# A change to a kernel

A Trainium2 kernel in Tile. Each change is traced through the code before it is run; then its result is given, and at the end why.

## The reference

~~~python
import numpy as np
import jax
import jax.numpy as jnp
def _softmax(x, axis=-1):
    return jax.nn.softmax(x, axis=axis)
def _gelu(x):
    return jax.nn.gelu(x, approximate=True)
def _silu(x):
    return jax.nn.silu(x)
def _sigmoid(x):
    return jax.nn.sigmoid(x)
def _layernorm(x, axis=-1, eps=1e-05):
    m = jnp.mean(x, axis=axis, keepdims=True)
    v = jnp.var(x, axis=axis, keepdims=True)
    return (x - m) / jnp.sqrt(v + eps)
def _scatter_add(tgt, idx, src, axis=0):
    return tgt.at[idx].add(src)
def _segment_sum(src, seg, n):
    return jax.ops.segment_sum(src, seg, n)
kernel_name = 'mk_adaln_d1_jaxref_r4_66d669'
def setup_inputs(seed: int=0):
    np.random.seed(seed)
    _w = jnp.asarray
    def _L0_attn_setup():
        import jax, jax.numpy as jnp
        import numpy as np
        H = 16
        E = 256
        D = E // H
        M = 256
        EPS = 1e-12
        key = jax.random.key(seed)
        ks = jax.random.split(key, 12)
        s = 0.02
        B, S = (8, 256)
        return {'hidden_states': jax.random.normal(ks[0], (B, S, E), jnp.float32), 'Wq': jax.random.normal(ks[1], (E, E), jnp.float32) * s, 'bq': jnp.zeros((E,), jnp.float32), 'Wk': jax.random.normal(ks[2], (E, E), jnp.float32) * s, 'bk': jnp.zeros((E,), jnp.float32), 'Wv': jax.random.normal(ks[3], (E, E), jnp.float32) * s, 'bv': jnp.zeros((E,), jnp.float32), 'dist_emb': jax.random.normal(ks[4], (2 * M - 1, D), jnp.float32) * s, 'Wo': jax.random.normal(ks[5], (E, E), jnp.float32) * s, 'bo': jnp.zeros((E,), jnp.float32), 'ln_gamma': jnp.ones((E,), jnp.float32), 'ln_beta': jnp.zeros((E,), jnp.float32)}
    _L0_attn_in = _L0_attn_setup()
    def _L0_ffn_setup():
        import jax, jax.numpy as jnp
        import numpy as np
        B, T, D_IN, D_OUT = (4, 512, 256, 256)
        N_EXPERTS, N_ACTIVE = (8, 2)
        key = jax.random.key(seed)
        k1, k2, k3, k4, k5 = jax.random.split(key, 5)
        s_in = 1.0 / np.sqrt(D_IN)
        x = jax.random.normal(k1, (B, T, D_IN), dtype=jnp.float32)
        w_router = jax.random.uniform(k2, (N_EXPERTS, D_IN), jnp.float32, -s_in, s_in)
        b_router = jax.random.uniform(k3, (N_EXPERTS,), jnp.float32, -s_in, s_in)
        w_experts = jax.random.uniform(k4, (N_EXPERTS, D_OUT, D_IN), jnp.float32, -s_in, s_in)
        b_experts = jax.random.uniform(k5, (N_EXPERTS, D_OUT), jnp.float32, -s_in, s_in)
        return {'x': x, 'w_router': w_router, 'b_router': b_router, 'w_experts': w_experts, 'b_experts': b_experts}
    _L0_ffn_in = _L0_ffn_setup()
    _L0_c = _w((lambda *s: np.random.randn(*s).astype(np.float32) * 0.05)(16, 256))
    _L0_wmod = _w((lambda *s: np.random.randn(*s).astype(np.float32) * 0.05)(256, 6 * 256) * 256 ** (-0.5))
    _d = {'L0_attn_hidden_states': _L0_attn_in['hidden_states'], 'L0_attn_Wq': _L0_attn_in['Wq'], 'L0_attn_bq': _L0_attn_in['bq'], 'L0_attn_Wk': _L0_attn_in['Wk'], 'L0_attn_bk': _L0_attn_in['bk'], 'L0_attn_Wv': _L0_attn_in['Wv'], 'L0_attn_bv': _L0_attn_in['bv'], 'L0_attn_dist_emb': _L0_attn_in['dist_emb'], 'L0_attn_Wo': _L0_attn_in['Wo'], 'L0_attn_bo': _L0_attn_in['bo'], 'L0_attn_ln_gamma': _L0_attn_in['ln_gamma'], 'L0_attn_ln_beta': _L0_attn_in['ln_beta'], 'L0_ffn_w_router': _L0_ffn_in['w_router'], 'L0_ffn_b_router': _L0_ffn_in['b_router'], 'L0_ffn_w_experts': _L0_ffn_in['w_experts'], 'L0_ffn_b_experts': _L0_ffn_in['b_experts'], 'L0_c': _L0_c, 'L0_wmod': _L0_wmod}
    _x0 = _d['L0_attn_hidden_states']
    _d['L0_attn_hidden_states'] = jax.random.normal(jax.random.fold_in(jax.random.key(seed), 1), (16, 512, 256), dtype=_x0.dtype)
    del _x0
    return _d
def reference(L0_attn_hidden_states, L0_attn_Wq, L0_attn_bq, L0_attn_Wk, L0_attn_bk, L0_attn_Wv, L0_attn_bv, L0_attn_dist_emb, L0_attn_Wo, L0_attn_bo, L0_attn_ln_gamma, L0_attn_ln_beta, L0_ffn_w_router, L0_ffn_b_router, L0_ffn_w_experts, L0_ffn_b_experts, L0_c, L0_wmod):
    def _L0_attn_ref(hidden_states, Wq, bq, Wk, bk, Wv, bv, dist_emb, Wo, bo, ln_gamma, ln_beta):
        import jax, jax.numpy as jnp
        import numpy as np
        H = 16
        E = 256
        D = E // H
        M = 256
        EPS = 1e-12
        B, S, _ = hidden_states.shape
        def heads(x):
            return x.reshape(B, S, H, D).transpose(0, 2, 1, 3)
        q = heads(hidden_states @ Wq + bq)
        k = heads(hidden_states @ Wk + bk)
        v = heads(hidden_states @ Wv + bv)
        scores = jnp.einsum('bhqd,bhkd->bhqk', q, k)
        pos_l = jnp.arange(S)[:, None]
        pos_r = jnp.arange(S)[None, :]
        dist_idx = pos_l - pos_r + M - 1
        pos_emb = dist_emb[dist_idx]
        rel_q = jnp.einsum('bhld,lrd->bhlr', q, pos_emb)
        rel_k = jnp.einsum('bhrd,lrd->bhlr', k, pos_emb)
        scores = (scores + rel_q + rel_k) / jnp.sqrt(jnp.asarray(D, scores.dtype))
        probs = jax.nn.softmax(scores, axis=-1)
        ctx = jnp.einsum('bhqk,bhkd->bhqd', probs, v)
        ctx = ctx.transpose(0, 2, 1, 3).reshape(B, S, E)
        h = ctx @ Wo + bo + hidden_states
        mu = jnp.mean(h, axis=-1, keepdims=True)
        var = jnp.mean(jnp.square(h - mu), axis=-1, keepdims=True)
        out = (h - mu) * jax.lax.rsqrt(var + EPS) * ln_gamma + ln_beta
        return out
    def _L0_ffn_ref(x, w_router, b_router, w_experts, b_experts):
        import jax, jax.numpy as jnp
        import numpy as np
        B, T, D_IN, D_OUT = (4, 512, 256, 256)
        N_EXPERTS, N_ACTIVE = (8, 2)
        gamma = jax.nn.softmax(jnp.einsum('btd,ed->bte', x, w_router) + b_router, axis=-1)
        _, expert_ids = jax.lax.top_k(gamma, N_ACTIVE)
        mask = (expert_ids[..., None] == jnp.arange(N_EXPERTS)).any(axis=-2)
        y_all = jnp.einsum('btd,eod->bteo', x, w_experts) + b_experts
        y = jnp.einsum('bte,bteo->bto', mask.astype(x.dtype), y_all)
        return y
    x = L0_attn_hidden_states
    mod = (_silu(L0_c) @ L0_wmod).reshape(L0_c.shape[0], 6, 1, -1)
    sa, ca, ga, sb, cb, gb = (mod[:, 0], mod[:, 1], mod[:, 2], mod[:, 3], mod[:, 4], mod[:, 5])
    ga = (2 * (ga >= 0) - 1) * jnp.maximum(jnp.abs(ga), 0.25)
    gb = (2 * (gb >= 0) - 1) * jnp.maximum(jnp.abs(gb), 0.25)
    h = _layernorm(x, axis=-1) * (1 + ca) + sa
    x = x + ga * _L0_attn_ref(h, L0_attn_Wq, L0_attn_bq, L0_attn_Wk, L0_attn_bk, L0_attn_Wv, L0_attn_bv, L0_attn_dist_emb, L0_attn_Wo, L0_attn_bo, L0_attn_ln_gamma, L0_attn_ln_beta)
    h = _layernorm(x, axis=-1) * (1 + cb) + sb
    x = x + gb * _L0_ffn_ref(h, L0_ffn_w_router, L0_ffn_b_router, L0_ffn_w_experts, L0_ffn_b_experts)
    return x
_drawn_inputs = setup_inputs
def setup_inputs(seed=0):
    import zlib
    import numpy as np
    out = dict(_drawn_inputs(seed))
    spreads = {'L0_attn_bq': (0.0, 0.8),
     'L0_attn_bk': (0.0, 2.0),
     'L0_attn_bv': (0.0, 0.38),
     'L0_attn_bo': (0.0, 0.308),
     'L0_attn_ln_gamma': (1.0, 0.2),
     'L0_attn_ln_beta': (0.0, 0.1)}
    factors = {'L0_attn_Wq': 8.0,
     'L0_attn_Wk': 8.0,
     'L0_attn_Wv': 7.136,
     'L0_attn_dist_emb': 8.0,
     'L0_attn_Wo': 3.45,
     'L0_ffn_b_experts': 4.674}
    for name, (base, spread) in spreads.items():
        noise = np.random.default_rng([zlib.crc32(name.encode()), seed]).standard_normal(out[name].shape)
        drawn = base * np.exp(spread * noise) if base else spread * noise
        out[name] = jnp.asarray(drawn.astype(out[name].dtype))
    for name, factor in factors.items():
        out[name] = (out[name] * factor).astype(out[name].dtype)
    return out
~~~

## The kernel

This version passes the check below. Parts that the changes do not touch are left out, as marked.

~~~python
from contextlib import ExitStack
import concourse.bass as bass
import concourse.tile as tile
from concourse import mybir
from concourse.masks import make_identity
from concourse._compat import with_exitstack
F32 = mybir.dt.float32
U32 = mybir.dt.uint32
AF = mybir.ActivationFunctionType
ALU = mybir.AluOpType
AX = mybir.AxisListType
PSUM = bass.MemoryType.PSUM
DRAM = bass.MemoryType.DRAM
P = 128
E = 256
S = 512
H = 16
D = 16
NX = 8
EPS_ADA = 1e-5
EPS_ATT = 1e-12
NP = 64
HB = 8
LQ = 64
RK = 128
VW = 17
@with_exitstack
def adaln_attention_moe_kernel(
    ctx: ExitStack,
    tc: tile.TileContext,
    x: bass.AP,
    wq: bass.AP,
    bq: bass.AP,
    wk: bass.AP,
    bk: bass.AP,
    wv: bass.AP,
    bv: bass.AP,
    dist_t: bass.AP,
    dist_rt: bass.AP,
    wo: bass.AP,
    bo: bass.AP,
    gamma: bass.AP,
    beta: bass.AP,
    wr_t: bass.AP,
    br: bass.AP,
    we_t: bass.AP,
    be: bass.AP,
    c: bass.AP,
    wmod: bass.AP,
    out: bass.AP,
):
    nc = tc.nc
    NB = x.shape[0]
    NL = S // P
    NE = E // P
    PE_ENGINES = {
        mybir.EngineType.PE, mybir.EngineType.DVE, mybir.EngineType.Activation,
        mybir.EngineType.Pool, mybir.EngineType.SP,
    }
    const = ctx.enter_context(tc.tile_pool(name="const", bufs=1))
    dram = ctx.enter_context(tc.tile_pool(name="dram", bufs=1, space=DRAM))
    ident = const.tile([P, P], F32, name="ident")
    make_identity(nc, ident)
    par = const.tile([P, 2], F32, name="par")
    mhalf = const.tile([P, NL], F32, name="mhalf")
    nc.gpsimd.memset(mhalf, -0.5)
    modT = const.tile([P, 4, NE, NB], F32, name="modT")
    t_f = const.tile([P, 2, 2 * S], F32, name="t_f")
    t_r = const.tile([P, 2, 2 * S], F32, name="t_r")
# ... lines 70 to 76 stand in the diff
    h_d = [dram.tile([P, NE, S], F32, tag=f"h_{b}", name=f"h_d{b}") for b in range(NB)]
    v_d = [dram.tile([P, NL, H * VW + 16], F32, tag=f"v_{b}", name=f"v_d{b}") for b in range(NB)]
    e_d = {
        (kind, s): dram.tile([8, 2, P, 4, P], F32, tag=f"e{kind}{s}", name=f"e{kind}_d{s}")
        for kind in "qk"
        for s in range(2)
    }
    rel_d = [dram.tile([P, P, S], F32, tag=f"rel_{n}", name=f"rel_d{n}") for n in range(8)]
    with tc.tile_pool(name="setup", bufs=1) as su, tc.tile_pool(
        name="setup_ps", bufs=2, space=PSUM
    ) as sups:
        for cc in range(NE):
            for pa in range(2):
                for t in range(4):
                    row = cc * P + t * 32 + pa * D
                    nc.sync.dma_start(
                        out=wo_sb[pa * 64 + t * D : pa * 64 + (t + 1) * D, cc, :],
                        in_=wo[row : row + D, :],
                    )
        m8 = su.tile([P, 8], F32, name="m8")
        nc.gpsimd.memset(m8, 1.0)
        nc.gpsimd.affine_select(
            out=m8, in_=m8, compare_op=ALU.is_ge, fill=0.0,
            base=0, pattern=[[-16, 8]], channel_multiplier=1,
        )
        nc.gpsimd.affine_select(
            out=m8, in_=m8, compare_op=ALU.is_ge, fill=0.0,
            base=15, pattern=[[16, 8]], channel_multiplier=-1,
        )
        nc.vector.tensor_reduce(
            par, m8.rearrange("p (t a) -> p a t", a=2), AX.X, ALU.add
        )
        c_sb = su.tile([NB, E], F32, name="c_sb")
        nc.sync.dma_start(out=c_sb, in_=c)
        wm = su.tile([P, NE, 6 * E], F32, name="wm")
        nc.scalar.dma_start(out=wm, in_=wmod.rearrange("(kc p) n -> p kc n", p=P))
        gb_in = su.tile([NB, 2, E], F32, name="gb_in")
        nc.sync.dma_start(out=gb_in[:, 0, :], in_=gamma.partition_broadcast(NB))
        nc.sync.dma_start(out=gb_in[:, 1, :], in_=beta.partition_broadcast(NB))
        ext = su.tile([D, 2 * S], F32, name="ext")
        nc.sync.dma_start(out=ext[:, 0:256], in_=dist_t[:, 255:511])
        nc.sync.dma_start(out=ext[:, 256:767], in_=dist_t)
        nc.vector.tensor_copy(ext[:, 767:1024], ext[:, 766:767].to_broadcast([D, 257]))
        rev = su.tile([D, 2 * S], F32, name="rev")
        nc.scalar.dma_start(out=rev[:, 256:767], in_=dist_rt)
        nc.scalar.dma_start(out=rev[:, 767:1023], in_=dist_rt[:, 0:256])
        nc.vector.tensor_copy(rev[:, 0:256], rev[:, 256:257].to_broadcast([D, 256]))
        nc.gpsimd.memset(t_f, 0.0)
        nc.vector.memset(t_r, 0.0)
        for t in range(4):
            for i in range(2):
                rows = slice(32 * t + 16 * i, 32 * t + 16 * i + 16)
                nc.sync.dma_start(out=t_f[rows, i, i : 2 * S], in_=ext[:, 0 : 2 * S - i])
                nc.scalar.dma_start(
                    out=t_r[rows, i, i : 2 * S - 1], in_=rev[:, 0 : 2 * S - 1 - i]
                )
        sc = su.tile([NB, E], F32, name="sc")
        nc.scalar.activation(sc, c_sb, AF.Exp, scale=-1.0)
        nc.vector.tensor_scalar(sc, sc, 1.0, None, ALU.add)
        nc.vector.reciprocal(sc, sc)
        nc.vector.tensor_tensor(sc, sc, c_sb, ALU.mult)
        scT = su.tile([P, NE, NB], F32, name="scT")
        for cc in range(NE):
            pt = sups.tile([P, NB], F32, tag="sps", name=f"scT_{cc}")
            nc.tensor.transpose(pt, sc[:, cc * P : (cc + 1) * P], ident[:NB, :NB])
            nc.vector.tensor_copy(scT[:, cc, :], pt)
        pm = sups.tile([P, 4, NE, NB], F32, tag="sps", name="pm")
        for k, kind in enumerate((0, 1, 3, 4)):
            for cc in range(NE):
                col = kind * E + cc * P
# ... lines 147 to 152 left out
        for k in (1, 3):
            nc.vector.tensor_scalar(modT[:, k], modT[:, k], 1.0, None, ALU.add)
        pg = sups.tile([NB, 2, E], F32, tag="sps", name="pg")
        for k, kind in enumerate((2, 5)):
            for kc in range(NE):
                nc.tensor.matmul(
                    pg[:, k, :], scT[:, kc, :], wm[:, kc, kind * E : (kind + 1) * E],
                    start=(kc == 0), stop=(kc == NE - 1),
                )
        gates = su.tile([NB, 2, E], F32, name="gates")
        nc.vector.tensor_copy(gates, pg)
        sign = su.tile([NB, 2, E], F32, name="sign")
        nc.vector.tensor_scalar(sign, gates, 0.0, 2.0, ALU.is_ge, ALU.mult)
        nc.vector.tensor_scalar(sign, sign, -1.0, None, ALU.add)
        mag = su.tile([NB, 2, E], F32, name="mag")
        nc.vector.scalar_tensor_tensor(mag, gates, -1.0, gates, ALU.mult, ALU.max)
        nc.vector.tensor_scalar(mag, mag, 0.25, None, ALU.max)
        nc.vector.tensor_tensor(gates, mag, sign, ALU.mult)
        gm = su.tile([NB, 3, E], F32, name="gm")
        nc.vector.tensor_tensor(gm[:, 0, :], gates[:, 0, :], gb_in[:, 0, :], ALU.mult)
        nc.vector.tensor_tensor(gm[:, 1, :], gates[:, 0, :], gb_in[:, 1, :], ALU.mult)
        nc.vector.tensor_copy(gm[:, 2, :], gates[:, 1, :])
        nc.sync.dma_start(out=gates_d, in_=gm)
    ctx.enter_context(tc.manual_schedule(engines=PE_ENGINES))
    ps = ctx.enter_context(tc.tile_pool(name="ps", bufs=7, space=PSUM))
    ps_c = ctx.enter_context(tc.tile_pool(name="ps_c", bufs=1, space=PSUM))
    rblk = ctx.enter_context(tc.tile_pool(name="rblk", bufs=2))
    stp = ctx.enter_context(tc.tile_pool(name="stp", bufs=5))
    def bank(name):
        return ps.tile([P, S], F32, tag="g", name=name)
    class Rel:
        def __init__(self):
            self.qe = {}
            self.ke = {}
            self.r = {}
        @staticmethod
        def at(n):
            s, m = n // 32, n % 32
            return s, m // 8, m % 8 // 2, m % 2
        def wants(self, n):
            s, lb, rb, lh = self.at(n)
            w = []
            if rb == 0:
                w += [("q", s, lb * 2 + lh, g) for g in range(2)]
            if lh == 0:
                w += [("k", s, rb * 2 + g // 2, g % 2) for g in range(4)]
            return w
        def load(self, w):
            kind, s, o, g = w
            e = stp.tile([P, 4, P], F32, tag=f"{kind}e", name=f"{kind}e_{s}_{o}_{g}")
            nc.sync.dma_start(out=e, in_=e_d[kind, s][o, g])
            (self.qe if kind == "q" else self.ke)[(o, g)] = e
        def q_set(self, n, g):
            s, lb, rb, lh = self.at(n)
            if g == 0:
                self.r[n] = rblk.tile([P, LQ, RK], F32, tag="r", name=f"r_{n}")
            e = self.qe[(lb * 2 + lh, g // 2)]
# ... lines 210 to 216 stand in the diff
                        e[32 * t : 32 * t + 32, (g % 2) * 2 + a, :],
# ... lines 218 to 228 stand in the diff
            bs = [bank(f"pk_{n}_{g}_{t}") for t in range(4)]
            for a in range(4):
                for t in range(4):
                    rp = rb * RK + 32 * g + 8 * t + 2 * a
                    m0 = S - 1 + lb * P + lh * LQ - rp
                    nc.tensor.matmul(
                        bs[t][:, a * 128 : (a + 1) * 128],
                        e[32 * t : 32 * t + 32, a, :],
                        t_f[32 * t : 32 * t + 32, :, m0 : m0 + LQ],
                        start=True, stop=True,
                    )
            for t in range(4):
                o = 32 * g + 8 * t
                dst = self.r[n][:, :, o : o + 8]
                nc.vector.tensor_tensor(
                    dst, bs[t].rearrange("p (r l) -> p l r", r=8), dst, ALU.add
                )
        def store(self, n):
            s, lb, rb, lh = self.at(n)
            nc.scalar.dma_start(
                out=rel_d[s * 4 + lb][
                    :, lh * LQ : (lh + 1) * LQ, rb * RK : (rb + 1) * RK
                ],
                in_=self.r.pop(n),
            )
# ... lines 254 to 261 stand in the diff
            nc.sync.dma_start(out=w_sb[name], in_=w.rearrange("(kc p) n -> p kc n", p=P))
        bcol = pcon.tile([P, 3, NE], F32, name="bcol")
        for n, bias in enumerate((bq, bk, bo)):
# ... lines 265 to 272 stand in the diff
            mv = p2.tile([P, NL, 2], F32, tag="mv", name=f"mv_{b}")
            for lb in range(NL):
                nc.vector.bn_stats(stats[:, lb, :], xt[:, lb, :])
                nc.vector.bn_aggr(mv[:, lb, :], stats[:, lb, :])
            rstd = p2.tile([P, NL], F32, tag="rstd", name=f"rstd_{b}")
            sqrt_inv(rstd, mv[:, :, 1], EPS_ADA)
            for lb in range(NL):
                nc.vector.tensor_scalar(
# ... lines 281 to 287 stand in the diff
                for lb in range(NL):
                    nc.tensor.transpose(
                        pt[:, lb * P : (lb + 1) * P], xt[:, lb, cc * P : (cc + 1) * P], ident
                    )
                nc.scalar.activation(
# ... lines 293 to 305 stand in the diff
                for cc in range(NE):
                    pp = bank(f"{name}p_{b}_{cc}")
                    for kc in range(NE):
                        nc.tensor.matmul(
                            pp, w_sb[name][:, kc, cc * P : (cc + 1) * P], hT[:, kc, :],
                            start=(kc == 0), stop=(kc == NE - 1),
                        )
                    nc.scalar.activation(
                        te[:, cc, :], pp, AF.Identity, bias=bcol[:, n, cc : cc + 1]
                    )
                    nc.sync.dma_start(
                        out=dst[bb * H + cc * 8 : bb * H + cc * 8 + 8].rearrange(
                            "h d l -> (h d) l"
# ... lines 319 to 325 stand in the diff
                pp = bank(f"vp_{b}_{rb}")
                for kc in range(NE):
                    nc.tensor.matmul(
                        pp[:, 0:E], hT[:, kc, rb * P : (rb + 1) * P], w_sb["wv"][:, kc, :],
                        start=(kc == 0), stop=(kc == NE - 1),
                    )
                nc.vector.tensor_tensor(
                    v[:, rb, 0 : H * VW].rearrange("p (h d) -> p h d", d=VW)[:, :, 0:D],
                    pp[:, 0:E].rearrange("p (h d) -> p h d", d=D),
# ... lines 335 to 357 stand in the diff
                        nc.tensor.transpose(
                            pt[:, j * P : (j + 1) * P],
# ... lines 360 to 374 stand in the diff
            for g in range(4):
# ... lines 376 to 406 stand in the diff
    u3 = ctx.enter_context(tc.tile_pool(name="u3", bufs=3))
    we_sb = fcon.tile([P, NE, NX * E], F32, name="we_sb")
    nc.sync.dma_start(out=we_sb, in_=we_t.rearrange("(kc p) n -> p kc n", p=P))
    wr_sb = fcon.tile([P, NE, NX], F32, name="wr_sb")
    nc.sync.dma_start(out=wr_sb, in_=wr_t.rearrange("(kc p) n -> p kc n", p=P))
    be_sb = fcon.tile([NX, E], F32, name="be_sb")
    nc.sync.dma_start(out=be_sb, in_=be)
    br_b = fcon.tile([P, NX], F32, name="br_b")
    nc.sync.dma_start(out=br_b, in_=br.partition_broadcast(P))
    iota8 = fcon.tile([P, NX], F32, name="iota8")
    nc.gpsimd.iota(
        iota8, pattern=[[1, NX]], base=0, channel_multiplier=0,
        allow_small_or_imprecise_dtypes=True,
    )
    def place(u):
        s, lb, bb = u // 32, u % 32 // 8, u % 8
        return s, lb, bb, s * HB + bb
    units = {}
    def load_scores(u, g):
        s, lb, bb, b = place(u)
        h0 = bb * H + (g // 2) * 8 + g % 2
        st = sp.tile([P, 4, S], F32, tag="s", name=f"s_{u}_{g}")
        nc.sync.dma_start(
            out=st, in_=rel_d[s * 4 + lb][h0 : h0 + 7 : 2].rearrange("h l r -> l h r")
        )
        units[u]["s", g] = st
    def load_k(u, cc):
        s, lb, bb, b = place(u)
        kt = kp.tile([P, S], F32, tag="k", name=f"k_{u}_{cc}")
        nc.sync.dma_start(
            out=kt,
            in_=k_d[s][bb * H + cc * 8 : bb * H + cc * 8 + 8].rearrange("h d l -> (h d) l"),
        )
        units[u]["k", cc] = kt
    def load_q(u):
        s, lb, bb, b = place(u)
        lcols = slice(lb * P, (lb + 1) * P)
        qs = u1.tile([P, NE, P], F32, tag="qs", name=f"qs_{u}")
        for cc in range(NE):
            nc.sync.dma_start(
                out=qs[:, cc, :],
                in_=q_d[s][bb * H + cc * 8 : bb * H + cc * 8 + 8, :, lcols].rearrange(
# ... lines 449 to 454 stand in the diff
        units[u]["q"] = qm
    def load_rest(u):
        s, lb, bb, b = place(u)
        lcols = slice(lb * P, (lb + 1) * P)
        v = u2.tile([P, NL, H * VW + 16], F32, tag="v", name=f"vu_{u}")
        nc.sync.dma_start(out=v, in_=v_d[b])
        units[u]["v"] = v
    def load_tail(u):
        s, lb, bb, b = place(u)
        lcols = slice(lb * P, (lb + 1) * P)
        hb = u1.tile([P, NE, P], F32, tag="hb", name=f"hbu_{u}")
        nc.sync.dma_start(out=hb, in_=h_d[b][:, :, lcols])
        xt = u1.tile([P, E], F32, tag="x", name=f"xu_{u}")
        nc.sync.dma_start(out=xt, in_=x[b, lcols, :])
        gt = u1.tile([P, 2, E], F32, tag="gt", name=f"gt_{u}")
        nc.sync.dma_start(out=gt, in_=gates_d[b, 0:2].partition_broadcast(P))
        gf = u2.tile([P, E], F32, tag="gf", name=f"gf_{u}")
        nc.sync.dma_start(out=gf, in_=gates_d[b, 2].partition_broadcast(P))
        units[u].update(h=hb, x=xt, g=gt, gf=gf)
    def content(u, g):
        t_ = units[u]
        cc, pa = g // 2, g % 2
        bs = [bank(f"qk_{u}_{g}_{t}") for t in range(4)]
        for t in range(4):
            rows = slice(32 * t, 32 * t + 32)
            nc.tensor.matmul(
                bs[t], t_["q"][rows, pa, cc, :], t_["k", cc][rows, :], start=True, stop=True
            )
        mx = u3.tile([P, 4], F32, tag="mx", name=f"mx_{u}_{g}")
        st = t_["s", g]
        for t in range(4):
            nc.vector.tensor_tensor_reduce(
                st[:, t, :], bs[t], st[:, t, :], 0.25, -3.0e38, ALU.add, ALU.max,
                mx[:, t : t + 1],
            )
        nc.vector.tensor_scalar(mx, mx, -1.0, None, ALU.mult)
        t_["m", g] = mx
    def exps(u, g, ts):
        t_ = units[u]
        for t in ts:
            nc.scalar.activation(
                t_["s", g][:, t, :], t_["s", g][:, t, :], AF.Exp, bias=t_["m", g][:, t : t + 1]
            )
    def turn(u, g, t, on_act):
        t_ = units[u]
        pt = bank(f"pt_{u}_{g}_{t}")
        for rb in range(NL):
            cols = slice(rb * P, (rb + 1) * P)
            nc.tensor.transpose(pt[:, cols], t_["s", g][:, t, cols], ident)
        pT = tp.tile([P, S], F32, tag="pT", name=f"pT_{u}_{g}_{t}")
        if on_act:
            nc.scalar.copy(pT, pt)
        else:
            nc.vector.tensor_copy(pT, pt)
        t_["p", g, t] = pT
    def context(u, g):
        t_ = units[u]
# ... lines 512 to 514 left out
        pTs = [t_.pop(("p", g, t)) for t in range(4)]
        for rb in range(NL):
            for t in range(4):
                h = (g // 2) * 8 + 2 * t + g % 2
                nc.tensor.matmul(
                    pc[32 * t : 32 * t + 32, g, :],
                    t_["v"][:, rb, h * VW : h * VW + 32],
                    pTs[t][:, rb * P : (rb + 1) * P],
                    start=(rb == 0), stop=(rb == NL - 1), tile_position=(0, 32 * t),
                )
        if g == 3:
            cT = u1.tile([P, 4, P], F32, tag="cT", name=f"cT_{u}")
            nc.scalar.copy(cT, pc)
            t_["cT"] = cT
    def back(u):
        t_ = units[u]
# ... lines 531 to 533 left out
                pcl[:, 4 * g : 4 * g + 4, :].rearrange("p h d -> p (h d)"), t_["cT"][:, g, :],
                ident,
            )
        rsum = u2.tile([P, H], F32, tag="rsum", name=f"rsum_{u}")
        nc.vector.reciprocal(rsum, pcl[:, :, D])
        cx = u1.tile([P, H, D], F32, tag="cx", name=f"cx_{u}")
        nc.vector.tensor_tensor(
            cx, pcl[:, :, 0:D], rsum.unsqueeze(2).to_broadcast([P, H, D]), ALU.mult
        )
        t_["cx"] = cx.rearrange("p h d -> p (h d)")
    def contextT(u):
        t_ = units[u]
        pct = bank(f"pct_{u}")
        for cc in range(NE):
            cols = slice(cc * P, (cc + 1) * P)
            nc.tensor.transpose(pct[:, cols], t_["cx"][:, cols], ident)
        cxT = u1.tile([P, NE, P], F32, tag="cxT", name=f"cxT_{u}")
        nc.scalar.copy(cxT.rearrange("p c l -> p (c l)"), pct[:, 0:E])
        t_["cxT"] = cxT
    def project(u):
        t_ = units[u]
        ph = bank(f"ph_{u}")[:, 0:E]
        for cc in range(NE):
            cols = slice(cc * P, (cc + 1) * P)
            nc.tensor.matmul(
                ph[:, cols], t_["h"][:, cc, :], ident, start=True, stop=False,
                is_transpose=True,
            )
            for kc in range(NE):
                nc.tensor.matmul(
                    ph[:, cols], t_["cxT"][:, kc, :], wo_sb[:, kc, cols],
                    start=False, stop=(kc == NE - 1),
                )
        stats = u2.tile([P, 6], F32, tag="stats", name=f"stats2_{u}")
        mv = u2.tile([P, 2], F32, tag="mv", name=f"mv2_{u}")
        nc.vector.bn_stats(stats, ph)
        nc.vector.bn_aggr(mv, stats)
        rstd = u2.tile([P, 1], F32, tag="rstd", name=f"rstd2_{u}")
        sqrt_inv(rstd, mv[:, 1:2], EPS_ATT)
        t_["ln"] = (ph, mv, rstd)
    def residual(u):
        t_ = units[u]
        ph, mv, rstd = t_.pop("ln")
        x2 = u2.tile([P, E], F32, tag="x2", name=f"x2_{u}")
        nc.vector.tensor_scalar(x2, ph, mv[:, 0:1], rstd, ALU.subtract, ALU.mult)
        nc.gpsimd.tensor_tensor(x2, x2, t_["g"][:, 0, :], ALU.mult)
        nc.gpsimd.tensor_tensor(x2, x2, t_["g"][:, 1, :], ALU.add)
        nc.gpsimd.tensor_tensor(x2, x2, t_["x"], ALU.add)
        t_["x2"] = x2
    def norm2(u):
        t_ = units[u]
        stats = u2.tile([P, 6], F32, tag="stats", name=f"stats3_{u}")
        mv = u2.tile([P, 2], F32, tag="mv", name=f"mv3_{u}")
        nc.vector.bn_stats(stats, t_["x2"])
        nc.vector.bn_aggr(mv, stats)
# ... lines 589 to 595 stand in the diff
        b = place(u)[3]
        pt = bank(f"fpt_{u}")
        hT = u2.tile([P, NE, P], F32, tag="hT", name=f"fhT_{u}")
        for cc in range(NE):
            cols = slice(cc * P, (cc + 1) * P)
            nc.tensor.transpose(pt[:, cols], t_["xn"][:, cols], ident)
        for cc in range(NE):
            nc.scalar.activation(
                hT[:, cc, :], pt[:, cc * P : (cc + 1) * P], AF.Identity,
                bias=modT[:, 2, cc, b : b + 1], scale=modT[:, 3, cc, b : b + 1],
            )
        t_["hT"] = hT
    def route(u):
        t_ = units[u]
        pl = bank(f"fpl_{u}")[:, 0:NX]
        for kc in range(NE):
            nc.tensor.matmul(
                pl, t_["hT"][:, kc, :], wr_sb[:, kc, :], start=(kc == 0), stop=(kc == NE - 1)
            )
        lg = u2.tile([P, NX], F32, tag="lg", name=f"flg_{u}")
        nc.vector.tensor_tensor(lg, pl, br_b, ALU.add)
        top = u2.tile([P, 8], F32, tag="top", name=f"ftop_{u}")
        nc.vector.max(out=top, in_=lg)
        idx = u2.tile([P, 8], U32, tag="idx", name=f"fidx_{u}")
        nc.vector.max_index(out=idx, in_max=top, in_values=lg)
        idf = u2.tile([P, 2], F32, tag="idf", name=f"fidf_{u}")
        nc.vector.tensor_copy(idf, idx[:, 0:2])
        first = u2.tile([P, NX], F32, tag="first", name=f"ffirst_{u}")
        nc.vector.tensor_scalar(first, iota8, idf[:, 0:1], None, ALU.is_equal)
        mask = u2.tile([P, NX], F32, tag="mask", name=f"fmask_{u}")
        nc.vector.scalar_tensor_tensor(
            mask, iota8, idf[:, 1:2], first, ALU.is_equal, ALU.add
        )
        t_["mask"] = mask
    def mask_t(u):
        t_ = units[u]
        pmt = bank(f"fpmt_{u}")[0:NX, 0:P]
        nc.tensor.transpose(pmt, t_["mask"], ident)
        maskT = u1.tile([NX, P], F32, tag="maskT", name=f"fmaskT_{u}")
        nc.scalar.copy(maskT, pmt)
        t_["maskT"] = maskT
    def bias(u):
        t_ = units[u]
        pb = bank(f"fpb_{u}")[:, 0:E]
        nc.tensor.matmul(pb, t_["maskT"], be_sb, start=True, stop=True)
        y = u2.tile([P, E], F32, tag="y", name=f"fy_{u}")
        nc.scalar.copy(y, pb)
        t_["y"] = y
    def experts(u, pr):
        t_ = units[u]
        py = bank(f"fpy_{u}_{pr}")
        for kc in range(NE):
            nc.tensor.matmul(
                py, t_["hT"][:, kc, :], we_sb[:, kc, pr * 2 * E : (pr + 1) * 2 * E],
                start=(kc == 0), stop=(kc == NE - 1),
            )
        for j in range(2):
            e = 2 * pr + j
            nc.vector.scalar_tensor_tensor(
                t_["y"], py[:, j * E : (j + 1) * E], t_["mask"][:, e : e + 1], t_["y"],
# ... lines 656 to 666 stand in the diff
    for u in range(NP):
        z = 16 * u
# ... lines 669 to 710 stand in the diff
    import numpy as np
    import concourse.bacc as bacc
    from concourse.bass_utils import run_bass_kernel_spmd
    a = {k: np.asarray(v) for k, v in inputs.items()}
    dist_t = a["L0_attn_dist_emb"].T
    experts_t = a["L0_ffn_w_experts"].transpose(2, 0, 1)
    layout = [
        ("x", a["L0_attn_hidden_states"]),
        ("wq", a["L0_attn_Wq"]),
        ("bq", a["L0_attn_bq"]),
        ("wk", a["L0_attn_Wk"]),
        ("bk", a["L0_attn_bk"]),
        ("wv", a["L0_attn_Wv"]),
        ("bv", a["L0_attn_bv"]),
        ("dist_t", dist_t),
        ("dist_rt", dist_t[:, ::-1]),
        ("wo", a["L0_attn_Wo"]),
        ("bo", a["L0_attn_bo"]),
        ("gamma", a["L0_attn_ln_gamma"]),
        ("beta", a["L0_attn_ln_beta"]),
        ("wr_t", a["L0_ffn_w_router"].T),
        ("br", a["L0_ffn_b_router"]),
        ("we_t", experts_t.reshape(experts_t.shape[0], -1)),
        ("be", a["L0_ffn_b_experts"]),
        ("c", a["L0_c"]),
        ("wmod", a["L0_wmod"]),
    ]
    nc = bacc.Bacc("TRN2", target_bir_lowering=False, num_devices=1)
    arrays, args = {}, []
    for name, v in layout:
        v = np.ascontiguousarray(v)
        arrays[f"in_{name}"] = v
        args.append(
            nc.dram_tensor(
                f"in_{name}", v.shape, mybir.dt.from_np(v.dtype), kind="ExternalInput"
            ).ap()
        )
    shape = a["L0_attn_hidden_states"].shape
    args.append(nc.dram_tensor("out_x", shape, F32, kind="ExternalOutput").ap())
    with tile.TileContext(nc) as tc:
        adaln_attention_moe_kernel(tc, *args)
    r = run_bass_kernel_spmd(nc, [arrays], core_ids=[0])
    return r.results[0]["out_x"]
~~~

## The check

Each version is built for the chip and then run in the instruction-level simulator with its race detector on. The run must end, and the outputs must be finite and agree with the reference within bounds. A version can fail by a data race, a semaphore race, a deadlock, NaN or inf, wrong values, a read of memory that it has not written, or a refusal by the build. The simulator fills memory that was never written with NaN and refuses most reads of bytes that still belong to an earlier tile. Tile gives a tile its slot at its first write; tiles of one tag take their slots in the order in which the code first writes them, while other ready work may be reordered; a deadlock over slots is found when the kernel is built. The race detector takes semaphore waits and drains, with what follows from them, as order. Queue order serves between TensorE's matmuls and transposes, except in the row-tile case below; on another engine it does not order a compute instruction's write after an earlier compute instruction's read, whatever the distance. It also counts as data races, when nothing orders them, two engines on one PSUM bank and 32-partition quadrant, reads included; two matmuls from different row tiles of one tiling mode into one bank and quadrant; and two Pool instructions in which different Q7 cores both read or both write the same 16 partitions, the cores being counted from each operand's start partition. A wait on an engine's compute instruction covers its earlier compute instructions. Most reads of SBUF or PSUM bytes last written under another tensor's name are refused, padding included.

## Change 1, to the kernel above

~~~diff
--- before.py
+++ after.py
@@ -70,7 +70,7 @@
     wo_sb = const.tile([P, NE, E], F32, name="wo_sb")
     gates_d = dram.tile([NB, 3, E], F32, name="gates_d")
     def sqrt_inv(dst, var, eps):
-        nc.gpsimd.tensor_scalar(dst, var, eps, None, ALU.add)
+        nc.vector.tensor_scalar(dst, var, eps, None, ALU.add)
         nc.gpsimd.tensor_tensor(dst, dst, mhalf[:, : dst.shape[1]], ALU.pow)
     q_d = [dram.tile([P, D, S], F32, tag=f"q_{s}", name=f"q_d{s}") for s in range(2)]
     k_d = [dram.tile([P, D, S], F32, tag=f"k_{s}", name=f"k_d{s}") for s in range(2)]
@@ -210,7 +210,7 @@
             bs = [bank(f"pq_{n}_{g}_{t}") for t in range(4)]
             for a in range(2):
                 for t in range(4):
-                    lp = lb * P + lh * LQ + 16 * g + 4 * t + 2 * a
+                    lp = lb * P + lh * LQ + 16 * g + 8 * a + 2 * t
                     m0 = S - 1 - lp + rb * RK
                     nc.tensor.matmul(
                         bs[t][:, a * 256 : (a + 1) * 256],
@@ -218,11 +218,11 @@
                         t_r[32 * t : 32 * t + 32, :, m0 : m0 + RK],
                         start=True, stop=True,
                     )
+            dst = self.r[n][:, 16 * g : 16 * g + 16, :].rearrange(
+                "p (a t i) r -> p t a (i r)", a=2, t=4
+            )
             for t in range(4):
-                o = 16 * g + 4 * t
-                nc.scalar.copy(
-                    self.r[n][:, o : o + 4, :].rearrange("p l r -> p (l r)"), bs[t]
-                )
+                nc.scalar.copy(dst[:, t], bs[t].rearrange("p (a c) -> p a c", a=2))
         def k_set(self, n, g):
             s, lb, rb, lh = self.at(n)
             e = self.ke[(rb * 2 + g // 2, g % 2)]
@@ -254,8 +254,8 @@
     rel = Rel()
     with ExitStack() as pro:
         pcon = pro.enter_context(tc.tile_pool(name="pcon", bufs=1))
-        p1 = pro.enter_context(tc.tile_pool(name="p1", bufs=1))
         p2 = pro.enter_context(tc.tile_pool(name="p2", bufs=2))
+        p3 = pro.enter_context(tc.tile_pool(name="p3", bufs=3))
         w_sb = {}
         for name, w in (("wq", wq), ("wk", wk), ("wv", wv)):
             w_sb[name] = pcon.tile([P, NE, E], F32, tag=name, name=f"{name}_sb")
@@ -265,8 +265,8 @@
             nc.sync.dma_start(out=bcol[:, n, :], in_=bias.rearrange("(cc p) -> p cc", p=P))
         bv_b = pcon.tile([P, E], F32, name="bv_b")
         nc.sync.dma_start(out=bv_b, in_=bv.partition_broadcast(P))
-        def prepare(b):
-            s, bb = b // HB, b % HB
+        xts = {}
+        def normalize(b):
             xt = p2.tile([P, NL, E], F32, tag="xt", name=f"xt_{b}")
             nc.sync.dma_start(out=xt, in_=x[b].rearrange("(lb p) e -> p lb e", p=P))
             stats = p2.tile([P, NL, 6], F32, tag="stats", name=f"stats_{b}")
@@ -281,7 +281,10 @@
                     xt[:, lb, :], xt[:, lb, :], mv[:, lb, 0:1], rstd[:, lb : lb + 1],
                     ALU.subtract, ALU.mult,
                 )
-            yield
+            xts[b] = xt
+        def prepare(b):
+            s, bb = b // HB, b % HB
+            xt = xts.pop(b)
             hT = p2.tile([P, NE, S], F32, tag="hT", name=f"hT_{b}")
             for cc in range(NE):
                 pt = bank(f"hTp_{b}_{cc}")
@@ -293,13 +296,15 @@
                     hT[:, cc, :], pt, AF.Identity,
                     bias=modT[:, 0, cc, b : b + 1], scale=modT[:, 1, cc, b : b + 1],
                 )
+            if b + 1 < NB:
+                normalize(b + 1)
+            yield
             hb = p2.tile([P, NE, S], F32, tag="hb", name=f"hb_{b}")
             for cc in range(NE):
                 nc.gpsimd.tensor_scalar(
                     hb[:, cc, :], hT[:, cc, :], bcol[:, 2, cc : cc + 1], None, ALU.add
                 )
             nc.sync.dma_start(out=h_d[b], in_=hb)
-            yield
             for n, name in enumerate(("wq", "wk")):
                 te = p2.tile([P, NE, S], F32, tag=f"{name}e", name=f"{name}e_{b}")
                 dst = (q_d, k_d)[n][s]
@@ -319,7 +324,7 @@
                         ),
                         in_=te[:, cc, :],
                     )
-                yield
+                    yield
             v = p2.tile([P, NL, H * VW + 16], F32, tag="v", name=f"v_{b}")
             nc.gpsimd.memset(v, 1.0)
             for rb in range(NL):
@@ -335,23 +340,39 @@
                     bv_b.rearrange("p (h d) -> p h d", d=D),
                     ALU.add,
                 )
+                if rb % 2 == 1:
+                    yield
             nc.sync.dma_start(out=v_d[b], in_=v)
+        def stationary(s):
+            jobs = [("q", 0), ("q", 1)] + [("k", o) for o in range(8)]
+            jobs += [("q", o) for o in range(2, 8)]
+            raws = []
+            def load():
+                if jobs:
+                    kind, o = jobs.pop(0)
+                    raw = p3.tile([P, D, 64], F32, tag="raw", name=f"raw_{kind}{s}_{o}")
+                    src = (q_d if kind == "q" else k_d)[s]
+                    nc.sync.dma_start(out=raw, in_=src[:, :, o * 64 : (o + 1) * 64])
+                    raws.append((kind, o, raw))
+            load()
+            load()
             yield
-        def stationary(s, kind):
-            src = (q_d if kind == "q" else k_d)[s]
-            for o in range(8):
-                raw = p2.tile([P, D, 64], F32, tag="raw", name=f"raw_{kind}{s}_{o}")
-                nc.sync.dma_start(out=raw, in_=src[:, :, o * 64 : (o + 1) * 64])
+            while raws:
+                kind, o, raw = raws.pop(0)
+                load()
                 rot = p2.tile([P, 8, 8, D], F32, tag="rot", name=f"rot_{kind}{s}_{o}")
                 if kind == "q":
-                    v = raw.rearrange("p d (g t a i) -> p g a t i d", g=4, t=4, a=2)
+                    nc.vector.tensor_copy(
+                        rot.rearrange("p j m d -> p (j m) d"),
+                        raw.rearrange("p d l -> p l d"),
+                    )
                 else:
                     v = raw.rearrange("p d (g t a i) -> p g a t i d", g=2, t=4, a=4)
-                for j in range(8):
-                    n = v.shape[2]
-                    nc.gpsimd.tensor_copy(
-                        rot[:, j].rearrange("p (t i) d -> p t i d", i=2), v[:, j // n, j % n]
-                    )
+                    for j in range(8):
+                        nc.vector.tensor_copy(
+                            rot[:, j].rearrange("p (t i) d -> p t i d", i=2),
+                            v[:, j // 4, j % 4],
+                        )
                 for g in range(2):
                     pt = bank(f"ep_{kind}{s}_{o}_{g}")
                     for j in range(4):
@@ -360,15 +381,12 @@
                             rot[:, 4 * g + j].rearrange("p m d -> p (m d)"), ident,
                         )
                     e = p2.tile([P, 4, P], F32, tag="e", name=f"e_{kind}{s}_{o}_{g}")
-                    if g == 0:
-                        nc.scalar.copy(e.rearrange("p j b -> p (j b)"), pt)
-                    else:
-                        nc.vector.tensor_copy(e.rearrange("p j b -> p (j b)"), pt)
+                    nc.scalar.copy(e.rearrange("p j b -> p (j b)"), pt)
                     nc.sync.dma_start(out=e_d[kind, s][o, g], in_=e)
+                yield
         def blocks(n):
             for w in rel.wants(n):
                 rel.load(w)
-            yield
             for g in range(4):
                 rel.q_set(n, g)
                 yield
@@ -376,31 +394,30 @@
                 rel.k_set(n, g)
                 yield
             rel.store(n)
-        LEAD = 9
+        LEAD = 10
+        def chain(gens):
+            for g in gens:
+                yield from g
+        def merge(a, na, b, nb):
+            done = 0
+            for i, _ in enumerate(a):
+                while done * na < (i + 1) * nb and next(b, b) is not b:
+                    done += 1
+            for _ in b:
+                pass
+        normalize(0)
         for b in range(HB):
             for _ in prepare(b):
                 pass
-        for kind in "qk":
-            stationary(0, kind)
-        gens = [blocks(n) for n in range(LEAD)]
-        for b in range(HB, NB):
-            work = prepare(b)
-            other = gens.pop(0)
-            for _ in work:
-                next(other, None)
-                next(other, None)
-            for _ in other:
-                pass
-        for other in gens:
-            for _ in other:
-                pass
-        for kind in "qk":
-            stationary(1, kind)
+        merge(
+            chain([prepare(b) for b in range(HB, NB)] + [stationary(1)]), 7 * HB + 17,
+            chain([stationary(0)] + [blocks(n) for n in range(LEAD)]), 17 + 8 * LEAD,
+        )
         for w in rel.wants(LEAD):
             rel.load(w)
     fcon = ctx.enter_context(tc.tile_pool(name="fcon", bufs=1))
     sp = ctx.enter_context(tc.tile_pool(name="sp", bufs=4))
-    tp = ctx.enter_context(tc.tile_pool(name="tp", bufs=5))
+    tp = ctx.enter_context(tc.tile_pool(name="tp", bufs=6))
     kp = ctx.enter_context(tc.tile_pool(name="kp", bufs=3))
     u1 = ctx.enter_context(tc.tile_pool(name="u1", bufs=1))
     u2 = ctx.enter_context(tc.tile_pool(name="u2", bufs=2))
@@ -449,6 +466,9 @@
                     "h d l -> (h d) l"
                 ),
             )
+        units[u]["qs"] = qs
+    def mask_q(u):
+        qs = units[u].pop("qs")
         qm = u2.tile([P, 2, NE, P], F32, tag="qm", name=f"qm_{u}")
         for pa in range(2):
             nc.gpsimd.tensor_scalar(qm[:, pa], qs, par[:, pa : pa + 1], None, ALU.mult)
@@ -589,7 +609,7 @@
         rstd = u2.tile([P, 1], F32, tag="rstd", name=f"rstd3_{u}")
         sqrt_inv(rstd, mv[:, 1:2], EPS_ADA)
         xn = u1.tile([P, E], F32, tag="xn", name=f"xn_{u}")
-        nc.gpsimd.tensor_scalar(xn, t_["x2"], mv[:, 0:1], rstd, ALU.subtract, ALU.mult)
+        nc.vector.tensor_scalar(xn, t_["x2"], mv[:, 0:1], rstd, ALU.subtract, ALU.mult)
         t_["xn"] = xn
     def modulate(u):
         t_ = units[u]
@@ -656,11 +676,12 @@
                 ALU.mult, ALU.add,
             )
         if pr == NX // 2 - 1:
-            s, lb, bb, b = place(u)
             nc.gpsimd.tensor_tensor(t_["y"], t_["y"], t_["gf"], ALU.mult)
             nc.gpsimd.tensor_tensor(t_["y"], t_["y"], t_["x2"], ALU.add)
-            nc.sync.dma_start(out=out[b, lb * P : (lb + 1) * P, :], in_=t_["y"])
-            del units[u]
+    def finish(u):
+        s, lb, bb, b = place(u)
+        nc.sync.dma_start(out=out[b, lb * P : (lb + 1) * P, :], in_=units[u]["y"])
+        del units[u]
     slots = {}
     def at(slot, order, fn, *args):
         slots.setdefault(slot, []).append((order, len(slots.get(slot, ())), fn, args))
@@ -669,42 +690,45 @@
         for g in range(4):
             q0 = z + 4 * g
             at(q0 - 12, 0, load_scores, u, g)
-            at(q0 - 4, 1, content, u, g)
-            at(q0 - 2, 5, exps, u, g, (0, 1))
-            at(q0 - 1, 5, exps, u, g, (2, 3))
+            at(q0 - 4, 5, content, u, g)
+            at(q0 - 2, 7, exps, u, g, (0, 1))
+            at(q0 - 1, 7, exps, u, g, (2, 3))
             for t in range(4):
-                at(q0 + t, 3, turn, u, g, t, q0 + t - z >= 8)
-            at(q0 + 5, 2, context, u, g)
-        at(z - 15, 0, lambda u: units.setdefault(u, {}), u)
+                at(q0 + t, 3, turn, u, g, t, t > 0)
+            at(q0 + 5, 4, context, u, g)
+        at(z - 16, 0, lambda u: units.setdefault(u, {}), u)
         at(z - 13, 0, load_k, u, 0)
         at(z - 6, 0, load_k, u, 1)
-        at(z - 12, 0, load_q, u)
-        at(z - 8, 0, load_rest, u)
-        at(z + 12, 0, load_tail, u)
+        at(z - 15, 0, load_q, u)
+        at(z - 7, 0, mask_q, u)
+        at(z - 9, 0, load_rest, u)
+        at(z + 15, 0, load_tail, u)
         z += 16
-        at(z + 2, 6, back, u)
-        at(z + 4, 6, contextT, u)
-        at(z + 6, 6, project, u)
-        at(z + 7, 6, residual, u)
-        at(z + 9, 6, norm2, u)
-        at(z + 10, 6, modulate, u)
-        at(z + 12, 6, route, u)
-        at(z + 14, 6, mask_t, u)
-        at(z + 16, 0, bias, u)
+        at(z + 3, 6, back, u)
+        at(z + 5, 3.5, contextT, u)
+        at(z + 7, 6, project, u)
+        at(z + 8, 0, residual, u)
+        at(z + 10, 0, norm2, u)
+        at(z + 11, 6, modulate, u)
+        at(z + 13, 7, route, u)
+        at(z + 15, 7, mask_t, u)
+        at(z + 16, 7, bias, u)
         for pr in range(4):
-            at(z + 16 + 2 * pr, 7, experts, u, pr)
+            at(z + 18 + 4 * pr, 6, experts, u, pr)
+        at(z + 33, 0, finish, u)
         z -= 16
         n = u + LEAD
         if n < NP:
-            for g in range(4):
-                at(z + 1 + 2 * g, 4, rel.q_set, n, g)
-                at(z + 9 + 2 * g, 4, rel.k_set, n, g)
-            at(z + 17, 0, rel.store, n)
+            for g, o in enumerate((1, 5, 9, 11)):
+                at(z + o, 6 if o % 4 == 1 else 2, rel.q_set, n, g)
+            for g, o in enumerate((13, 15, 19, 23)):
+                at(z + o, 6 if o % 4 == 1 else 2, rel.k_set, n, g)
+            at(z + 25, 0, rel.store, n)
         if n + 1 < NP:
-            for j, w in enumerate(rel.wants(n + 1)):
-                at(z + 10 + j, 0, rel.load, w)
-    first = min(slots)
-    for n in range(first, max(slots) + 1):
+            for w in rel.wants(n + 1):
+                o = 8 + w[3] if w[0] == "q" else (12, 14, 16, 20)[w[2] % 2 * 2 + w[3]]
+                at(z + o, 0, rel.load, w)
+    for n in range(min(slots), max(slots) + 1):
         for _, _, fn, args in sorted(slots.get(n, ()), key=lambda e: e[:2]):
             fn(*args)
 def kernel(**inputs):
~~~

### Trace

1. Hunks, in order.
 - `sqrt_inv`: the add moves from gpsimd to vector.
 - `q_set`: `lp` is renumbered, and the copy goes through a strided `dst`.
 - Pools: `p1` goes, `p3` (bufs=3) comes, and tag `raw` lives there.
 - `prepare` splits into `normalize` plus `prepare`, with new yields.
 - `stationary` is one prefetching generator over q and k, with rot copies on vector and e copies on scalar.
 - `blocks` loses a yield; LEAD is 10; `chain` and `merge` drive the prologue.
 - `tp` has 6 bufs.
 - `load_q` splits into `load_q` and `mask_q`; xn is made on vector; `finish` is split from `experts`.
 - The slot table is rewritten.

2. Does the q numbering agree between producer and consumer? The rot copy puts row l=8j+m at block j. The transpose gives rows m*16+d, and with m=2t+i that is partition 32t+16i+d. In `q_set`, `e[32 * t : 32 * t + 32, (g % 2) * 2 + a, :]` of half g//2 is block 2g+a, so l=16g+8a+2t+i. The new `16 * g + 8 * a + 2 * t` is i=0 of that, and t_r shifts by i. Bank columns are a*256+i*128+r. `"p (a t i) r -> p t a (i r)"` sends (a,i,r) to l=8a+2t+i. For g=3, t=3, a=1 the rows are 62 and 63, the last two. Rows i and columns r are adjacent in r[n], so (i r) is one run of 256 and the ScalarE operand is [P,2,256] on both sides. Values agree. Each t keeps its own bank, so row tiles do not meet.

3. k layout: `v[:, j // 4, j % 4]` equals the old `j // n` with n=4, and `k_set` is untouched. It is a three-free-dimension copy on VectorE, SBUF to SBUF, which is legal.

4. Are `merge` and the yield counts safe? `prepare` yields 1+2+2+2=7, and `stationary` yields 1+16=17. So a=7*8+17=73 and b=17+80=97, matching the arguments. Before the merge, prepare(0..7) ran completely, so q_d[0] and k_d[0] are whole when stationary(0) reads them. At i=0, two steps of b run (done 0 and 1, as 73<97). By i=55, done is 75, so stationary(0) ended long before stationary(1) starts after prepare(15). blocks(0) starts after all 16 jobs of stationary(0). `next(b, b)` yields None, and b itself only at the end. The chain keeps every DRAM write ahead of its read in code order, and Tile tracks those tiles.

5. `normalize(b+1)` is called inside prepare(b), after xt_b's last transposes. xt has 2 buffers and `xts.pop(b)` finds the entry: normalize(0) precedes the loop, and normalize(8) runs in prepare(7). For `raw`, two loads are made up front, then one pop and one load, so 3 are live against bufs=3. No printed line uses p1 any more.

6. The stp tags hold 5 slots. For k: n odd holds four tiles, used at z+13, 15, 19 and 23. The loads for n+1 come at z+12 (fifth slot), z+14, z+16 and z+20, each after the k_set that frees a slot. For q: at n=39 four tiles exist, and o=2 loads come at z+8 and z+9. The fifth slot and o0's slot (last used by n=38) serve them. For n=41 the loads come a unit later, with o0 and o1 finished. The prologue loads n=10's k tiles after blocks(9). First use of each is later: q_set(n+1) at z+17, k_set(n+1) at z+29.

7. rblk, bufs=2: r[n] lives from z+1 to `store` at z+25; r[n+1] starts at z+17, r[n+2] at z+33. The last q_set is at z+11 and the first k_set, which adds in place, at z+13.
 rel_d: unit 8k needs n=8k+7, stored at 16(8k-3)+25=128k-23, before load_scores at 128k-12. For k=0 the prologue stored n=0..9.

8. Could a main tile be needed before its slot is free?
 - pT: at q0+5, turn (order 3) precedes context (order 4), so 4+2=6 live, exactly `bufs=6`.
 - s: loaded q0-12, last turn q0+3; the fifth load comes at q0+4.
 - qs: z-15 to mask_q at z-7, next load z+1. qm: z-7 to z+8, third at z+25.
 - v: z-9 to z+17, third at z+23.
 - gf: z+15 to z+46, third at z+47, one slot clear.
 - hb, x, gt: z+15 to at most z+24, next z+31.
 - y: z+32 to finish at z+49; second z+48, third z+64.
 - hT, x2, mask: all end by z+46; thirds at z+59, z+56 and z+61.
 - cT, cx, cxT, xn and maskT end inside their own unit's turn.
 - k: three buffers, at most two or three live.
 Slots close without a cycle, since each wait is on an earlier line.

9. Key order: the units entry is at z-16, load_q z-15, mask_q z-7, content z-4. The mask is made at z+29, mask_t z+31, bias z+32 (same order 7, later slot), experts from z+34. residual at z+24 follows project at z+23. `finish` deletes the unit after the last expert at z+46. All present.

10. PSUM: 7+1 banks. ph is held from project (slot 7, order 6) to residual (next slot, order 0). Only exps come between, and they take no bank. q_set, k_set and content hold 4. For ps_c, cT is copied at z+17, back is at z+19 and the next pc at z+21 order 4. The lines that allocate pc and pcl are left out; every reader of either comes before the next context.

11. Space, main phase, bytes per partition: const 19520, rblk 65536, stp 20480, fcon 17536, sp 32768, tp 12288, kp 6144, u1 10752, u2 2×11104=22208, u3 96. The sum is 207328. The Trainium skill's SBUF page gives about 208 KiB usable, so about 5,500 remain. The prologue is near 184 KiB.

12. Engines: the vector add in `sqrt_inv` and the xn instruction take SBUF operands from partition 0, the xn instruction with [P,1] fp32 scalars. The vector page warns that same-engine read-after-write needs a semaphore; Tile emits those waits, and it emits the gpsimd pow's wait on vector too. turn with t=0 copies PSUM by vector, the rest by scalar; no gpsimd access to PSUM appears. `finish` reads y after the Pool writes, also tracked.

13. Weighing: no fault survives. The riskiest new access is the strided `dst[:, t]` copy, closed by `lp = ... + 8 * a + 2 * t` agreeing with the rot order; next come the pT count, exactly 6, and the space margin. The forecast is a pass.

Verdict before the run: it passes the check (chance of passing: 86 in 100).

### Result

The version passed the check. It also gave the right result on a Trainium2 chip.

## Why change 1 passed

A near version produced NaN or inf:

~~~text
NonfiniteError: rel_d1_114 has 32768 nan elements, 12.5%
~~~

From that version to this one:

~~~diff
--- before.py
+++ after.py
@@ -395,5 +395,5 @@
                 yield
             rel.store(n)
-        LEAD = 9
+        LEAD = 10
         def chain(gens):
             for g in gens:
~~~

The order that `LEAD` decides is between `rel.store` and `load_scores`. Unit 8k reads `rel_d[s * 4 + lb]`, which needs block n = 8k+7. Change 1 moves the store to `at(z + 25, 0, rel.store, n)`, with `n = u + LEAD`. `LEAD = 10` puts that store at slot 16(8k-3)+25 = 128k-23, before the first `at(q0 - 12, 0, load_scores, u, g)` at 128k-12.

With `LEAD = 9`, the only differing line, the store falls at 128k-7. The loads for g=0 at 128k-12 and g=1 at 128k-8 then come earlier in the code. A read written before the write gets no dependency on it, so it meets DRAM that the simulator filled with NaN.

The message fits for k=1. Unit 8 has s=0, lb=1, so it reads `rel_d1`; block 15 is stored at 121 and loads run at 116 and 120. One load covers 128·4·512 = 262144 elements, and one block holds 64 of 128 rows and 128 of 512 columns: an eighth, 32768, the reported 12.5%. The message does not name the pair, so block 15 is the likely one.

The old kernel stored at `z + 17`, slot 128k-15 with `LEAD = 9`, also in time. The rule comes from the code's slot arithmetic and the message.

The trace in hindsight. Step 7 decided it: it computed `128k-23, before load_scores at 128k-12`, and the recount agrees, for k=0 too, where the prologue's ten blocks cover units 0 to 7. The merge counts 73 and 97, the six pT tiles and the 207328-byte sum also recount correctly. Step 13 ranked the strided `dst[:, t]` copy above step 7's order, although the near version broke the latter. Step 10 rested partly on left-out lines that allocate `pc` and `pcl`; the pass settles that doubt for the simulator, and the chip run gave the right result.

To carry over. When a change delays a DRAM store in a slot schedule and raises the lead to compensate, recompute the last store's slot against the first load's slot for the tightest reader, since a load issued before its store in the code reads unwritten memory.
